# A change to a kernel

A Trainium2 kernel in raw Bass. Each change is traced through the code before it is run; then its result is given, and at the end why.

## The inputs

The reference program's inputs, by name, type and shape:

~~~text
L0_attn_x: float32 [4, 1024, 256]
L0_attn_miu_x: float32 [1, 1, 256]
L0_attn_lam: float32 [5, 1, 1, 256]
L0_attn_A: float32 [256, 160]
L0_attn_Bp: float32 [5, 32, 256]
L0_attn_td_miu: float32 [1, 1, 256]
L0_attn_tdA: float32 [256, 64]
L0_attn_tdB: float32 [64, 256]
L0_attn_u: float32 [4, 64]
L0_attn_Wk: float32 [256, 256]
L0_attn_Wv: float32 [256, 256]
L0_attn_Wr: float32 [256, 256]
L0_attn_Wo: float32 [256, 256]
L0_attn_Wg1: float32 [256, 160]
L0_attn_Wg2: float32 [160, 256]
L0_attn_gamma: float32 [256]
L0_attn_beta: float32 [256]
L0_ffn_Wr: float32 [256, 8]
L0_ffn_br: float32 [8]
L0_ffn_W1: float32 [8, 256, 512]
L0_ffn_b1: float32 [8, 512]
L0_ffn_W2: float32 [8, 512, 256]
L0_ffn_b2: float32 [8, 256]
~~~

## The kernel

This version passes the check below. Parts that the changes do not touch are left out, as marked.

~~~python
from contextlib import ExitStack
import numpy as np
import concourse.bass as bass
from concourse import mybir
F32 = mybir.dt.float32
F32R = mybir.dt.float32r
I32 = mybir.dt.int32
U32 = mybir.dt.uint32
ALU = mybir.AluOpType
ACT = mybir.ActivationFunctionType
AX = mybir.AxisListType
P = 128
NB, T, C = 4, 1024, 256
TOK = NB * T
CC = C // P
HEAD = 64
H2 = P // HEAD
NT = TOK // P
NCH = T // P
HID, E = 512, 8
HC = HID // P
LORA, NS = 32, 5
GR = NS * LORA
TDR = 64
GROUPS = CC * H2
EPS_LN = 1e-5
EPS_GN = 1e-5 * GROUPS
LEAF = 32
LEVELS = [0, 1, 2, 4, 8, 16]
UB = NB // 2
UN = UB * P
NU = 2 * NCH
FT = (TOK + E * (P - 1)) // P
FPT = FT // (NCH - 1)
MX, TDM, UU, LAM = [CC * n for n in range(4)]
NVEC = LAM + CC * NS
IDN, TRI, ONE = 0, P, 2 * P
NCONST = 3 * P
RANK8 = 0
TILE_AT = RANK8 + E * NT
TILE_NO = TILE_AT + E * NT
IOTA = TILE_NO + FT * (E - 1)
ROW = IOTA + P
SPARE = ROW + NT
NROUTE = SPARE + FT
CODES = NS * TOK
COLS = CC * UN
CHUNK_TOT = sum(COLS // B for B in (1, 2, 4, 8, 16, 32, 64))
NLEV = len(LEVELS)
NPAIR = NLEV + 2
LSTEP = 512 // (CC * UB)
NGROW = 7
NJ = 2 * NB
TC5 = NS * P
CSN, CRN = 64, 64
def seq(u, c):
    return 2 * c + u
def nth(u, c, n):
    return 2 * n + u + 1 if c == 0 else 5 * seq(u, c) + n + 1
def program(nc, io):
    with ExitStack() as ctx:
        def sb(name, shape, dt=F32):
            return ctx.enter_context(nc.sbuf_tensor(name, shape, dt))
        xnT = sb("xnT", [P, CC, NB, T + 1])
        w1 = sb("w1", [P, E * CC * HID])
        w2 = sb("w2", [P, E * HC * C])
        b1c = sb("b1c", [P, E * HC])
        bst = sb("bst", [P, NS, C], F32R)
        tdA = sb("tdA", [P, CC, TDR])
        tdB = sb("tdB", [TDR, C])
        wk, wr, wv, wo = (sb(n, [P, CC, C]) for n in ("wk", "wr", "wv", "wo"))
        wg1 = sb("wg1", [P, CC, GR])
        wg2 = sb("wg2", [P, 2, C])
        vec = sb("vec", [P, NVEC])
        gab = sb("gab", [P, 2, C])
        con = sb("con", [P, NCONST])
        msk = sb("msk", [P, len(LEVELS), LEAF], U32)
        brr = sb("brr", [P, E])
        S = sb("S", [P, 2, UB * CC, P])
        slot = sb("slot", [P, NT], I32)
        place = sb("place", [P, 2, NT], I32)
        placef = sb("placef", [P, 2, NT])
        src_row = sb("src_row", [P, FT], I32)
        dst_row = sb("dst_row", [P, FT], I32)
        spare = sb("spare", [P, FT])
        prob = sb("prob", [P, NT])
        expert = sb("expert", [1, FT], I32)
        small = sb("small", [P, 96])
        cd = sb("cd", [P, 2, NS, UN])
        mix = sb("mix", [P, 3, CC, UB, P])
        ba = sb("ba", [P, CC, UB, P])
        R = sb("R", [P, 2, CC, UB, P])
        K = sb("K", [P, 2, CC, UB, P])
        D = sb("D", [P, 2, 2 * CC * UN])
        V = sb("V", [P, 2, UB, C])
        tg = sb("tg", [P, 2, 2, UN])
        tw = sb("tw", [TDR, UN])
        AT = sb("AT", [P, 2, H2, CC, UB, P])
        AP_ = sb("AP_", [P, H2, CC, UB, LEAF])
        Ku = sb("Ku", [P, CC, UB, P])
        sq = sb("sq", [P, UB, C])
        yn = sb("yn", [P, UB, C])
        z = sb("z", [P, UB, C])
        Kt, zT = yn, sq
        res = sb("res", [P, 2, UB, C])
        xs = sb("xs", [P, 2, C])
        xsT = sb("xsT", [P, CC, P])
        hs = sb("hs", [P, HID])
        hsT = sb("hsT", [P, HC, P])
        ys = sb("ys", [P, 2, C])
        b2t = sb("b2t", [P, 2, C])
        gn2 = sb("gn2", [P, 2, UB * GROUPS])
        gv, gy = (gn2[:, n, :] for n in range(2))
        PS = [ctx.enter_context(nc.psum_tensor(f"PS{n}", [P, 512], F32)) for n in range(4)]
        YB = ctx.enter_context(nc.psum_tensor("YB", [P, 1024], F32))
        G = PS[0:2]
        FA, FB = PS[2], PS[3]
        LL = ctx.enter_context(nc.psum_tensor("LL", [P, 1024], F32))
        L = [LL[:, 0:512], LL[:, 512:1024]]
        pairs = LL[:, :].rearrange("p (g n) -> p g n", n=LSTEP)
        Y, BB = YB[:, 0:512], YB[:, 512:1024]
        xn_d = nc.dram_tensor("xn_d", [1 + TOK, C], F32, kind="Internal").ap()
        ys_d = nc.dram_tensor("ys_d", [1 + TOK + FT * P, C], F32, kind="Internal").ap()
        cdh_d = nc.dram_tensor("cdh_d", [LORA, CODES], F32, kind="Internal").ap()
        cdl_d = nc.dram_tensor("cdl_d", [LORA, CODES], F32, kind="Internal").ap()
        at_d = nc.dram_tensor("at_d", [TOK, C], F32, kind="Internal").ap()
        s = {n: ctx.enter_context(nc.semaphore("s_" + n)) for n in (
            "c1 c2 w x0 x1 x2 x3 x4 x5 x6 x7 xk ch0 ch1 cl0 cl1 z_pool omx bn ag ve rs nm xna xnd tr tc sc lg xx hm h hi lo "
            "ls bst wvc ew1 ew2 "
            "step exp cnt slot ohp inv srow drow ex "
            "cr0 cr1 "
            "ba mm m x tA tw tB d km k vm v rm r gm tg "
            "ku lev a gr big spread "
            "kT kt y sq S_dec sm S_new gg va gv gy yg ym yb z zt zc om res0 res1 o st0 st1 "
            "xs0 xs1 b20 b21 fxt fx fhm fhc fht fh fym fy ys0 ys1 "
            "fg0 fg1 fg2 fg3 fa0 fa1 fa2 fa3 fs fl out").split()}
        def cvec(col, cc):
            return vec[:, col + cc:col + cc + 1]
        def flat(a):
            return a.rearrange("p b n -> p (b n)")
        def flat4(a):
            return a.rearrange("p c b n -> p (c b n)")
        def heads(a):
            return a.rearrange("p (g i) -> p g i", i=HEAD)
        def bcast(a, n):
            return a.rearrange("p (g o) -> p g o", o=1).broadcast_to([a.shape[0], a.shape[1], n])
        ident = con[:, IDN:IDN + P]
        aT = AT[:, 0].rearrange("p h c b n -> p (h c b n)")
# ... lines 149 to 174 left out
        def xrow(j, shift):
            return xnT[:, :, j // 2, 512 * (j % 2) + shift:512 * (j % 2) + shift + 512]
        def moments_of(j):
            h = j % 2
            return (small[:, 64 * h:64 * h + 24].rearrange("p (t k) -> p t k", t=4),
                    small[:, 24 + 12 * h:32 + 12 * h].rearrange("p (t k) -> p t k", t=4),
                    small[:, 32 + 12 * h:36 + 12 * h], small[:, 88 + 4 * h:92 + 4 * h])
        def pair_of(j):
            return G if j % 2 == 0 else [FA, FB]
        def kept(d, j, t):
            return d[:, TC5 * (4 * j + t):TC5 * (4 * j + t + 1)]
        def xunit(u, c, shift):
            return xnT[:, :, UB * u:UB * (u + 1), c * P + shift:c * P + shift + P]
        def mixture(u, c, n):
            if (u, c) == (1, 0):
                return (yn, z, sq)[n % 3][:, :, :].rearrange("p b n -> p (b n)").rearrange("p (c b n) -> p c b n", c=CC, b=UB)
            return mix[:, n % 3, :, :, :]
        def mixed_in(u, c, n, cc):
            return mixture(u, c, n)[:, cc, :, :].rearrange("p b n -> p (b n)")
        def steps(u, c):
            if (u, c) == (1, 0):
                return xs[:, :, :].rearrange("p t c -> p (t c)").rearrange("p (c b n) -> p c b n", c=CC, b=UB)
            return ba[:, :, :, :]
        def totals(u, B):
            at = 0 if B == 1 else sum(COLS // b for b in (1, 2, 4, 8, 16, 32, 64) if b < B)
            return D[:, u, at:at + COLS // B]
        USE = {n: i for i, n in enumerate(("m0", "m1", "tw", "m2", "d", "k", "m3", "v", "m4", "r", "tg"))}
        def bank(u, c, name):
            return [FA, FB][USE[name] % 2] if (u, c) == (1, 0) else G[(USE[name] + u) % 2]
        def setup_done(eng):
            eng.wait_ge(s["sc"], NJ)
            eng.wait_ge(s["hm"], NJ)
            eng.wait_ge(s["h"], NJ)
            eng.wait_ge(s["hi"], NJ)
            eng.wait_ge(s["lo"], NJ)
            eng.wait_ge(s["ls"], 1)
        def tensor_program(pe):
            def ln_transpose(j):
                pe.wait_ge(s["xna"], j + 1)
                pe.wait_ge(s["xnd"], j + 1)
                if j == 0:
                    pe.wait_ge(s["c1"], 80)
                elif j > 1:
                    pe.wait_ge(s["sc"], j - 1)
                for cc in range(CC):
                    for t in range(4):
                        i1 = pe.transpose(pair_of(j)[cc][:, P * t:P * (t + 1)], xtok[:, 4 * j + t, cc * P:(cc + 1) * P], ident)
                i1.then_inc(s["tr"])
            def ln_logits(j):
                pe.wait_ge(s["tc"], j + 1)
                for t in range(4):
                    n = 4 * j + t
                    for cc in range(CC):
                        i1 = pe.matmul(L[0][:, n * E:(n + 1) * E], xrow(j, 1)[:, cc, t * P:(t + 1) * P], wrt[:, cc, :], start=(cc == 0), stop=(cc == 1))
                i1.then_inc(s["lg"])
            def ln_codes(j):
                pe.wait_ge(s["xx"], j + 1)
                if j:
                    pe.wait_ge(s["h"], j)
                for g in range(NS):
                    for cc in range(CC):
                        for t in range(4):
                            i1 = pe.matmul(YB[LORA * t:LORA * (t + 1), g * P:(g + 1) * P], wA[:, cc, LORA * g:LORA * (g + 1)],
                                           xxb[j % 2][:, cc, t * P:(t + 1) * P], start=(cc == 0), stop=(cc == 1), tile_position=(0, LORA * t))
                i1.then_inc(s["hm"])
            def counts():
                oh = flat(res[:, 0, :, :])[:, 256:512]
                pe.wait_ge(s["step"], 8)
                pe.matmul(FA[:, 0:NT * E], con[:, TRI:TRI + P], oh, start=True, stop=True)
                pe.matmul(FB[:, 0:NT * E], con[:, ONE:ONE + P], oh, start=True, stop=True).then_inc(s["cnt"])
            def rows_of_tiles(g):
                pe.wait_ge(s["slot"], 6)
                pe.wait_ge(s["ohp"], g + 1)
                for t in range(8 * g, 8 * g + 8):
                    i1 = pe.matmul(Y[:, 0:FT], at_row[:, t, :], at_tile[:, t, :], start=(t == 0), stop=(t == NT - 1))
                if g == 3:
                    i1.then_inc(s["inv"])
            def mixed(u, c, n):
                q = seq(u, c)
                if n == 0:
                    pe.wait_ge(s[f"cr{u}"], CRN * (c + 1))
                    if q > 1:
                        pe.wait_ge(s["r"], q)
                    elif q:
                        pe.wait_ge(s["step"], 9)
                elif n == 1:
                    if q > 1:
                        pe.wait_ge(s["tg"], q)
                elif n == 2:
                    pe.wait_ge(s["m"], nth(u, c, 1))
                elif n == 3:
                    pe.wait_ge(s["d"], q + 1)
                else:
                    pe.wait_ge(s["m"], nth(u, c, 3))
                bk = bank(u, c, f"m{n}")
                for cc in range(CC):
                    i1 = pe.matmul(bk[:, cc * UN:(cc + 1) * UN], bst[:, n, cc * P:(cc + 1) * P], cd[:, u, n, :].bitcast(F32R), start=True, stop=True)
                i1.then_inc(s["mm"])
            def decay_down(u, c):
                q = seq(u, c)
                pe.wait_ge(s["x"], nth(u, c, 0))
                pe.wait_ge(s["m"], nth(u, c, 0))
                bk = bank(u, c, "tw")
                for cc in range(CC):
                    i1 = pe.matmul(bk[0:TDR, 0:UN], tdA[:, cc, :], mixed_in(u, c, 0, cc), start=(cc == 0), stop=(cc == 1))
                i1.then_inc(s["tA"])
            def decay_up(u, c):
                q = seq(u, c)
                pe.wait_ge(s["tw"], q + 1)
                bk = bank(u, c, "d")
                for cc in range(CC):
                    i1 = pe.matmul(bk[:, cc * UN:(cc + 1) * UN], tdB[:, cc * P:(cc + 1) * P], tw[:, :], start=True, stop=True)
                i1.then_inc(s["tB"])
            def project(u, c, name, w, n):
                for co in range(CC):
                    for cc in range(CC):
                        i1 = pe.matmul(bank(u, c, name)[:, co * UN:(co + 1) * UN], w[:, cc, co * P:(co + 1) * P], mixed_in(u, c, n, cc), start=(cc == 0), stop=(cc == 1))
                return i1
            def key(u, c):
                q = seq(u, c)
                pe.wait_ge(s["x"], nth(u, c, 1))
                pe.wait_ge(s["m"], nth(u, c, 2))
                project(u, c, "k", wk, 1).then_inc(s["km"])
            def value(u, c):
                q = seq(u, c)
                pe.wait_ge(s["x"], nth(u, c, 2))
                pe.wait_ge(s["k"], q + 1)
                bk = bank(u, c, "v")
                for b in range(UB):
                    for cc in range(CC):
                        i1 = pe.matmul(bk[:, b * C:(b + 1) * C], mixture(u, c, 2)[:, cc, b, :], wv[:, cc, :], start=(cc == 0), stop=(cc == 1))
                i1.then_inc(s["vm"])
            def receptance(u, c):
                q = seq(u, c)
                pe.wait_ge(s["x"], nth(u, c, 3))
                pe.wait_ge(s["v"], q + 1)
                project(u, c, "r", wr, 3).then_inc(s["rm"])
            def gate_down(u, c):
                q = seq(u, c)
                pe.wait_ge(s["x"], nth(u, c, 4))
                pe.wait_ge(s["m"], nth(u, c, 4))
                bk = bank(u, c, "tg")
                for k, (m0, m1) in enumerate(((0, P), (P, GR))):
                    for cc in range(CC):
                        i1 = pe.matmul(bk[0:m1 - m0, k * UN:(k + 1) * UN], wg1[:, cc, m0:m1], mixed_in(u, c, 4, cc), start=(cc == 0), stop=(cc == 1))
                i1.then_inc(s["gm"])
            def level(u, c, li):
# ... lines 322 to 332 left out
                for cc in range(CC):
                    for b in range(UB):
                        for k in range(P // LEAF):
                            at = slice(LEAF * k, LEAF * (k + 1))
                            for h in range(H2):
                                rows = slice(HEAD * h, HEAD * (h + 1))
                                now = R[rows, u, cc, b, at]
                                if li:
                                    B = LEVELS[li]
# ... lines 342 to 361 left out
            def key_back(u, c):
                q = seq(u, c)
                pe.wait_ge(s["gr"], NGROW * (q + 1))
                if q:
                    pe.wait_ge(s["o"], q)
                for b in range(UB):
                    for cc in range(CC):
                        i1 = pe.transpose(BB[:, b * C + cc * P:b * C + (cc + 1) * P], K[:, u, cc, b, :], ident)
                i1.then_inc(s["kT"])
# ... lines 371 to 389 left out
            def state(u, c):
                pe.wait_ge(s["kt"], seq(u, c) + 1)
                for b in range(UB):
                    for cc in range(CC):
                        for h in range(H2):
                            g = b * CC + cc
                            i1 = pe.matmul(BB[HEAD * h:HEAD * (h + 1), g * HEAD:(g + 1) * HEAD],
                                           Kt[:, b, cc * P + HEAD * h:cc * P + HEAD * (h + 1)], V[:, u, b, cc * P + h * HEAD:cc * P + (h + 1) * HEAD],
                                           start=True, stop=True, tile_position=(0, HEAD * h))
                i1.then_inc(s["sm"])
            def gate_up(u, c):
                q = seq(u, c)
                pe.wait_ge(s["tg"], q + 1)
                pe.wait_ge(s["S_new"], q + 1)
                for b in range(UB):
                    pe.matmul(BB[:, b * C:(b + 1) * C], tg[:, u, 0, b * P:(b + 1) * P], wg2[:, 0, :], start=True, stop=False)
                    i1 = pe.matmul(BB[:, b * C:(b + 1) * C], tg[0:GR - P, u, 1, b * P:(b + 1) * P], wg2[0:GR - P, 1, :], start=False, stop=True)
                i1.then_inc(s["gg"])
            def gated_back(u, c):
                pe.wait_ge(s["z"], seq(u, c) + 1)
                for b in range(UB):
                    for cc in range(CC):
                        i1 = pe.transpose(Y[:, b * C + cc * P:b * C + (cc + 1) * P], z[:, b, cc * P:(cc + 1) * P], ident)
                i1.then_inc(s["zt"])
            def output(u, c):
                pe.wait_ge(s["zc"], seq(u, c) + 1)
                for b in range(UB):
                    for cc in range(CC):
                        i1 = pe.matmul(BB[:, b * C:(b + 1) * C], zT[:, b, cc * P:(cc + 1) * P], wo[:, cc, :], start=(cc == 0), stop=(cc == 1))
                i1.then_inc(s["om"])
            number = {}
            def tokens(f):
                pe.wait_ge(s[f"xs{f % 2}"], 16 * (f // 2 + 1))
                if f == 0:
                    pe.wait_ge(s["ex"], 1)
                    pe.wait_ge(s["r"], 2)
                    pe.wait_ge(s["tg"], 2)
                else:
                    pe.wait_ge(s["fh"], f)
                for cc in range(CC):
                    i1 = pe.transpose(FA[:, cc * P:(cc + 1) * P], xs[:, f % 2, cc * P:(cc + 1) * P], ident)
                i1.then_inc(s["fxt"])
                number[f] = pe.value_load(expert[0:1, f:f + 1], min_val=0, max_val=E - 1)
            def hidden(f):
                pe.wait_ge(s["fx"], f + 1)
                if f:
                    pe.wait_ge(s["fy"], f)
                else:
                    pe.wait_ge(s["ew1"], 144)
                for cc in range(CC):
                    i1 = pe.matmul(FB[:, :], xsT[:, cc, :], w1[:, bass.ds(number[f] * (CC * HID) + cc * HID, HID)], start=(cc == 0), stop=(cc == 1))
                i1.then_inc(s["fhm"])
            def hidden_back(f):
                pe.wait_ge(s["fhc"], f + 1)
                for k in range(HC):
                    i1 = pe.transpose(FA[:, k * P:(k + 1) * P], hs[:, k * P:(k + 1) * P], ident)
                i1.then_inc(s["fht"])
            def down(f):
                pe.wait_ge(s["fh"], f + 1)
                if f == 0:
                    pe.wait_ge(s["ew2"], 128)
                for k in range(HC):
                    i1 = pe.matmul(FB[:, 0:C], hsT[:, k, :], w2[:, bass.ds(number[f] * (HC * C) + k * C, C)], start=(k == 0), stop=(k == HC - 1))
                i1.then_inc(s["fym"])
            for j in range(NJ + 1):
                if j < NJ:
                    ln_transpose(j)
                if j:
                    ln_logits(j - 1)
                    ln_codes(j - 1)
            counts()
            setup_done(pe)
            pe.wait_ge(s["bst"], 1)
            pe.wait_ge(s["w"], 192)
            mixed(0, 0, 0)
            mixed(1, 0, 0)
            mixed(0, 0, 1)
            mixed(1, 0, 1)
            decay_down(0, 0)
            decay_down(1, 0)
            mixed(0, 0, 2)
            decay_up(0, 0)
            rows_of_tiles(0)
            mixed(1, 0, 2)
            decay_up(1, 0)
            key(0, 0)
            rows_of_tiles(1)
            mixed(0, 0, 3)
            key(1, 0)
            rows_of_tiles(2)
            mixed(1, 0, 3)
            pe.wait_ge(s["wvc"], 1)
            value(0, 0)
            rows_of_tiles(3)
            mixed(0, 0, 4)
            receptance(0, 0)
            pe.wait_ge(s["z_pool"], 4)
            level(0, 0, 0)
# ... lines 488 to 612 left out
        def vector_program(dve):
# ... lines 614 to 627 left out
            def normalise(j):
                st, mv, rs, nm = moments_of(j)
                dve.wait_ge(s["rs"], j + 1)
                dve.scalar_tensor_tensor(nm, mv[:, :, 0], -1.0, rs, ALU.mult, ALU.mult).then_inc(s["nm"])
                for t in (2, 3):
                    i1 = dve.tensor_scalar(xtok[:, 4 * j + t, :], xall[:, 4 * j + t, :], mv[:, t, 0:1], rs[:, t:t + 1], ALU.subtract, ALU.mult)
                i1.then_inc(s["xnd"])
            def shifted(j):
                dve.wait_ge(s["tc"], j + 1)
                dve.wait_ge(s["sc"], j + 1)
                for cc in range(CC):
                    i1 = dve.scalar_tensor_tensor(xxb[j % 2][:, cc, :], xrow(j, 0)[:, cc, :], cvec(MX, cc), xxb[j % 2][:, cc, :], ALU.mult, ALU.add)
                i1.then_inc(s["xx"])
            def low_codes(j):
                dve.wait_ge(s["hi"], j + 1)
                if j > 1:
                    dve.wait_ge(s[f"cl{j % 2}"], CSN * (j // 2))
                dve.tensor_tensor(codes_l[j % 2].bitcast(F32R), codes_f[j % 2], codes_h[j % 2], ALU.subtract).then_inc(s["lo"])
            def logits():
                dve.wait_ge(s["lg"], NJ)
                dve.tensor_tensor(Lg, L[0][:, 0:NT * E].rearrange("p (t e) -> p t e", e=E),
                                  brr[:, :].rearrange("p (o e) -> p o e", o=1).broadcast_to([P, NT, E]), ALU.add).then_inc(s["ls"])
            def weights():
                dve.wait_ge(s["c2"], 80)
                dve.tensor_copy(bst[:, :, :], braw).then_inc(s["step"])
                dve.wait_ge(s["step"], 1)
                at = slice(2 * LORA, 4 * LORA)
                dve.tensor_tensor(bst[at, :, :], braw[at, :, :], bst[at, :, :].bitcast(F32), ALU.subtract).then_inc(s["bst"])
            def centred():
                mwv = small[:, 48:56]
                wv3 = wv[:, :, :].rearrange("p c (h i) -> p (c h) i", i=HEAD)
                dve.wait_ge(s["w"], 192)
                dve.tensor_reduce(mwv, wv3, AX.X, ALU.add).then_inc(s["step"])
                dve.wait_ge(s["step"], 2)
                dve.tensor_scalar(mwv, mwv, 1.0 / HEAD, None, ALU.mult).then_inc(s["step"])
                dve.wait_ge(s["step"], 3)
                dve.tensor_tensor(wv3, wv3, bcast(mwv, HEAD), ALU.subtract).then_inc(s["wvc"])
            def area(n):
                return flat(res[:, n // 2, :, :])[:, 256 * (n % 2):256 * (n % 2) + 256].rearrange("p (t e) -> p t e", e=E)
            ex, oh, pre, tot = (area(n) for n in range(4))
            Lg = lgs.rearrange("p (t e) -> p t e", e=E)
            m1 = small[:, 0:NT]
            tl, en = small[:, 32:40], small[:, 40:48]
            rank8 = rout[:, RANK8:RANK8 + NT * E].rearrange("p (t e) -> p t e", e=E)
            def step(n, i1):
                i1.then_inc(s["step"])
                dve.wait_ge(s["step"], n)
# ... lines 675 to 694 left out
            def totals_of_tiles():
                dve.wait_ge(s["cnt"], 1)
                dve.tensor_copy(pre, FA[:, 0:NT * E].rearrange("p (t e) -> p t e", e=E))
                step(9, dve.tensor_copy(tot, FB[:, 0:NT * E].rearrange("p (t e) -> p t e", e=E)))
                for e in range(E):
                    i1 = dve.tensor_tensor_scan(ex[:, :, e], tot[:, :, e], tot[:, :, e], 0.0, ALU.add, ALU.bypass)
                step(10, i1)
            def tiles_of_experts():
                cnt = ex[:, NT - 1, :]
                cmp = lgs.rearrange("p (e j) -> p e j", e=E)
                tile_at = rout[:, TILE_AT:TILE_AT + E * NT].rearrange("p (e j) -> p e j", e=E)
                step(11, dve.tensor_tensor(cmp, bcast(cnt, NT), tile_at, ALU.is_gt))
                step(12, dve.tensor_reduce(tl, cmp, AX.X, ALU.add))
                step(13, dve.tensor_tensor_scan(en, tl, tl, 0.0, ALU.add, ALU.bypass))
                step(14, dve.tensor_tensor(tl, en, tl, ALU.subtract))
                step(15, dve.tensor_scalar(tl, tl, float(P), None, ALU.mult))
            def places():
                step(16, dve.tensor_tensor(pre, pre, ex, ALU.add))
                step(17, dve.tensor_tensor(pre, pre, tot, ALU.subtract))
                step(18, dve.tensor_tensor(pre, pre, tl.rearrange("p (o e) -> p o e", o=1).broadcast_to([P, NT, E]), ALU.add))
            def slots():
                step(19, dve.tensor_tensor(pre, pre, oh, ALU.mult))
                step(20, dve.tensor_reduce(m1, pre, AX.X, ALU.add))
                dve.tensor_copy(slot[:, :], m1).then_inc(s["slot"])
# ... lines 719 to 730 left out
            def at_rows(g):
                iota = rout[:, IOTA:IOTA + P].rearrange("p (o n) -> p o n", o=1).broadcast_to([P, 8, P])
                dve.tensor_tensor(at_row[:, 8 * g:8 * g + 8, :], iota, bcast(placef[:, 1, 8 * g:8 * g + 8], P), ALU.is_equal).then_inc(s["ohp"])
            def rows_of_tiles():
                dve.wait_ge(s["inv"], 1)
                dve.tensor_copy(src_row[:, :], Y[:, 0:FT]).then_inc(s["srow"])
                dve.scalar_tensor_tensor(spare[:, :], Y[:, 0:FT], 0.0, rout[:, SPARE:SPARE + FT], ALU.is_equal, ALU.mult).then_inc(s["drow"])
                dve.wait_ge(s["drow"], 1)
                dve.tensor_tensor(dst_row[:, :], spare[:, :], Y[:, 0:FT], ALU.add).then_inc(s["drow"])
            def experts_of_tiles():
                tno = rout[0:1, TILE_NO:TILE_NO + FT * (E - 1)].rearrange("p (j e) -> p j e", e=E - 1)
                w2c = flat(res[0:1, 1, :, :])[:, 0:FT * (E - 1)].rearrange("p (j e) -> p j e", e=E - 1)
                ef = small[0:1, 0:FT]
                dve.wait_ge(s["slot"], 1)
                step(21, dve.tensor_tensor(w2c, tno, en[0:1, 0:E - 1].rearrange("p (o e) -> p o e", o=1).broadcast_to([1, FT, E - 1]), ALU.is_ge))
                step(22, dve.tensor_reduce(ef, w2c, AX.X, ALU.add))
                dve.tensor_copy(expert[:, :], ef).then_inc(s["ex"])
            def difference(u, c):
                q = seq(u, c)
                dve.tensor_tensor(steps(u, c), xunit(u, c, 0), xunit(u, c, 1), ALU.subtract).then_inc(s["ba"])
            def mixed(u, c, n):
                q = seq(u, c)
                dve.wait_ge(s["mm"], nth(u, c, n))
                dve.wait_ge(s["ba"], q + 1)
                if n == 0:
                    if q > 1:
                        dve.wait_ge(s["rm"], q)
                elif n == 1:
                    if q > 1:
                        dve.wait_ge(s["gm"], q)
                elif n == 2:
                    if q > 1:
                        dve.wait_ge(s["vm"], q)
                elif n == 3:
                    dve.wait_ge(s["tA"], q + 1)
                else:
                    dve.wait_ge(s["km"], q + 1)
                bk = bank(u, c, f"m{n}")
                for cc in range(CC):
                    i1 = dve.scalar_tensor_tensor(
                        mixed_in(u, c, n, cc), bk[:, cc * UN:(cc + 1) * UN], cvec(LAM + CC * n, cc),
                        steps(u, c)[:, cc, :, :].rearrange("p b n -> p (b n)"), ALU.add, ALU.mult)
                i1.then_inc(s["m"])
            def added(u, c, n):
                dve.wait_ge(s["m"], nth(u, c, n))
                buf = mixture(u, c, n)
                dve.tensor_tensor(buf, buf, xunit(u, c, 1), ALU.add).then_inc(s["x"])
            def key(u, c):
                q = seq(u, c)
                dve.wait_ge(s["km"], q + 1)
                dve.wait_ge(s["d"], q + 1)
                if q > 1:
                    dve.wait_ge(s["kT"], q - 1)
                dve.scalar_tensor_tensor(flat4(K[:, u]), D[:, u, 0:COLS], 1.0, bank(u, c, "k")[:, :], ALU.min, ALU.mult).then_inc(s["k"])
            def level(u, c, li):
                q = seq(u, c)
# ... lines 787 to 795 left out
                else:
                    B = LEVELS[li]
# ... lines 798 to 801 left out
            def grow(u, c, B, i):
# ... lines 803 to 807 left out
                if B >= 32:
                    dve.wait_ge(s["lev"], NPAIR * q + NLEV + (1 if B == 32 else 2))
                if B == 64 and q > 1:
                    dve.wait_ge(s["S_dec"], q - 1)
# ... lines 812 to 818 left out
            def levels(u, c, *of):
                for li in of:
                    level(u, c, li)
                    if li:
                        grow(u, c, LEVELS[li], li - 1)
            def decay_state(u, c):
                q = seq(u, c)
                dve.wait_ge(s["y"], q + 1)
                dve.wait_ge(s["gr"], NGROW * (q + 1))
                tot_ = D[:, u, CHUNK_TOT:CHUNK_TOT + CC * UB]
                for h in range(H2):
                    rows = slice(HEAD * h, HEAD * (h + 1))
                    Sh = S[rows, u, :, HEAD * h:HEAD * (h + 1)].rearrange("p (b c) i -> p c b i", b=UB)
                    for cc in range(CC):
                        i1 = dve.tensor_tensor(Sh[:, cc], Sh[:, cc], bcast(tot_[rows, cc * UB:(cc + 1) * UB], HEAD), ALU.mult)
                i1.then_inc(s["S_dec"])
            def add_state(u, c):
                q = seq(u, c)
                dve.wait_ge(s["sm"], q + 1)
                dve.wait_ge(s["S_dec"], q + 1)
                for h in range(H2):
                    rows = slice(HEAD * h, HEAD * (h + 1))
                    Sh = S[rows, u, :, HEAD * h:HEAD * (h + 1)]
                    i1 = dve.tensor_tensor(Sh, Sh, heads(BB[rows, 0:UB * CC * HEAD]), ALU.add)
                i1.then_inc(s["S_new"])
            def variance(u, c):
                q = seq(u, c)
                dve.wait_ge(s["sq"], q + 1)
                dve.tensor_reduce(gv, heads(flat(sq)), AX.X, ALU.add).then_inc(s["va"])
                dve.wait_ge(s["va"], q + 1)
                dve.tensor_scalar(gv, gv, 1.0 / HEAD, EPS_GN, ALU.mult, ALU.add).then_inc(s["gv"])
            def normed(u, c):
                q = seq(u, c)
                dve.wait_ge(s["gy"], q + 1)
                dve.wait_ge(s["sm"], q + 1)
                dve.tensor_tensor(heads(flat(yn)), heads(Y[:, :]), bcast(gy, HEAD), ALU.mult).then_inc(s["yg"])
            def affine(u, c):
                q = seq(u, c)
                dve.wait_ge(s["yg"], q + 1)
                dve.tensor_tensor(yn[:, :, :], yn[:, :, :], gab[:, 0:1, :].broadcast_to([P, UB, C]), ALU.mult).then_inc(s["ym"])
                dve.wait_ge(s["ym"], q + 1)
                dve.tensor_tensor(yn[:, :, :], yn[:, :, :], gab[:, 1:2, :].broadcast_to([P, UB, C]), ALU.add).then_inc(s["yb"])
            def gated(u, c):
                q = seq(u, c)
                dve.wait_ge(s["gg"], q + 1)
                dve.wait_ge(s["yb"], q + 1)
                dve.tensor_tensor(flat(z), flat(yn), BB[:, :], ALU.mult).then_inc(s["z"])
            def out(u, c):
                dve.wait_ge(s["om"], seq(u, c) + 1)
                dve.wait_ge(s[f"res{u}"], 16 * (c + 1))
                r2 = flat(res[:, u, :, :])
                dve.tensor_tensor(r2, r2, BB[:, :], ALU.add).then_inc(s["o"])
            def expert_out(f):
                dve.wait_ge(s["fym"], f + 1)
                dve.wait_ge(s[f"b2{f % 2}"], 16 * (f // 2 + 1))
                if f > 1:
                    dve.wait_ge(s[f"ys{f % 2}"], 16 * (f // 2))
                dve.tensor_tensor(ys[:, f % 2, :], FB[:, 0:C], b2t[:, f % 2, :], ALU.add).then_inc(s["fy"])
            def sums(b, ks):
                dve.wait_ge(s[f"fa{b}"], 16)
                dve.wait_ge(s[f"fg{b}"], 16)
                for k in ks:
                    n = b * NCH + k
                    i1 = dve.scalar_tensor_tensor(fa[:, b, k, :], fg[:, b, k, :], prob[:, n:n + 1], fa[:, b, k, :], ALU.mult, ALU.add)
                return i1
# ... lines 884 to 1044 left out
        def scalar_program(act):
            def normalise(j):
                st, mv, rs, nm = moments_of(j)
                act.wait_ge(s["nm"], j + 1)
                for t in range(2):
                    i1 = act.activation(xtok[:, 4 * j + t, :], xall[:, 4 * j + t, :], ACT.Identity, bias=nm[:, t:t + 1], scale=rs[:, t:t + 1])
                i1.then_inc(s["xna"])
            def columns(j):
                act.wait_ge(s["tr"], j + 1)
                for cc in range(CC):
                    i1 = act.activation(xrow(j, 1)[:, cc, :], pair_of(j)[cc][:, :], ACT.Copy)
                i1.then_inc(s["tc"])
                if j > 1:
                    act.wait_ge(s["hm"], j - 1)
                for cc in range(CC):
                    i1 = act.activation(xxb[j % 2][:, cc, :], pair_of(j)[cc][:, :], ACT.Copy, scale=omx[:, cc:cc + 1])
                i1.then_inc(s["sc"])
            def codes(j):
                act.wait_ge(s["hm"], j + 1)
                if j > 1:
                    act.wait_ge(s["lo"], j - 1)
                act.activation(codes_f[j % 2].rearrange("p (t g) -> p t g", g=NS), YB[:, 0:TC5].rearrange("p (g t) -> p t g", g=NS), ACT.Tanh).then_inc(s["h"])
                act.wait_ge(s["h"], j + 1)
                if j > 1:
                    act.wait_ge(s[f"ch{j % 2}"], CSN * (j // 2))
                act.activation(codes_h[j % 2].bitcast(F32R), codes_f[j % 2], ACT.Copy).then_inc(s["hi"])
            def exponentials():
                ex = flat(res[:, 0, :, :])[:, 0:256]
                act.wait_ge(s["step"], 5)
                act.activation(ex, ex, ACT.Exp).then_inc(s["exp"])
            def decay_down(u, c):
                q = seq(u, c)
                act.wait_ge(s["tA"], q + 1)
                if q:
                    act.wait_ge(s["tB"], q)
                act.activation(tw[:, :], bank(u, c, "tw")[0:TDR, 0:UN], ACT.Tanh).then_inc(s["tw"])
            def decay(u, c):
                q = seq(u, c)
                act.wait_ge(s["tB"], q + 1)
                if q > 1:
                    act.wait_ge(s["gr"], NGROW * (q - 2) + 1)
                for cc in range(CC):
                    i1 = act.activation(D[:, u, cc * UN:(cc + 1) * UN], bank(u, c, "d")[:, cc * UN:(cc + 1) * UN], ACT.Exp, bias=cvec(TDM, cc))
                i1.then_inc(s["d"])
            def value(u, c):
                q = seq(u, c)
                act.wait_ge(s["vm"], q + 1)
                if q > 1:
                    act.wait_ge(s["sm"], q - 1)
                act.activation(flat(V[:, u, :, :]), bank(u, c, "v")[:, :], ACT.Copy).then_inc(s["v"])
            def receptance(u, c):
                q = seq(u, c)
                act.wait_ge(s["rm"], q + 1)
                if q > 1:
                    act.wait_ge(s["y"], q - 1)
                act.activation(flat4(R[:, u]), bank(u, c, "r")[:, :], ACT.Copy).then_inc(s["r"])
            def gate_down(u, c):
                q = seq(u, c)
                act.wait_ge(s["gm"], q + 1)
                if q > 1:
                    act.wait_ge(s["gg"], q - 1)
                for k, rows in enumerate((P, GR - P)):
                    i1 = act.activation(tg[0:rows, u, k, :], bank(u, c, "tg")[0:rows, k * UN:(k + 1) * UN], ACT.Tanh)
                i1.then_inc(s["tg"])
            def bonus(u, c):
                q = seq(u, c)
                act.wait_ge(s["k"], q + 1)
                if q:
                    act.wait_ge(s["lev"], NPAIR * (q - 1) + 1)
                for cc in range(CC):
                    i1 = act.activation(Ku[:, cc, :, :].rearrange("p b n -> p (b n)"), K[:, u, cc, :, :].rearrange("p b n -> p (b n)"),
                                        ACT.Copy, scale=cvec(UU, cc))
                i1.then_inc(s["ku"])
            def block(u, c, B):
                q = seq(u, c)
                act.wait_ge(s["lev"], NPAIR * q + NLEV + (1 if B == 32 else 2))
                if q > 1:
                    act.wait_ge(s["y"], q - 1)
                for s0 in range(0, P, 2 * B):
                    i1 = act.activation(AT[s0:s0 + B, u, :, :, :, s0 + B:s0 + 2 * B].rearrange("p h c b n -> p (h c b) n"),
                                        pairs[s0:s0 + B, :, 0:B], ACT.Copy)
                i1.then_inc(s["big"])
            def spread(u, c):
                act.wait_ge(s["a"], NLEV * (seq(u, c) + 1))
                for k in range(P // LEAF):
                    at = slice(LEAF * k, LEAF * (k + 1))
                    i1 = act.activation(AT[at, u, :, :, :, at].rearrange("p h c b n -> p (h c b) n"),
                                        AP_[at, :, :, :, :].rearrange("p h c b n -> p (h c b) n"), ACT.Copy)
                i1.then_inc(s["spread"])
            def key_back(u, c):
                q = seq(u, c)
                act.wait_ge(s["kT"], q + 1)
                if q:
                    act.wait_ge(s["z"], q)
                else:
                    act.wait_ge(s["gm"], 2)
                act.activation(flat(Kt), BB[:, :], ACT.Copy).then_inc(s["kt"])
            def squares(u, c):
                q = seq(u, c)
                act.wait_ge(s["y"], q + 1)
                if q:
                    act.wait_ge(s["om"], q)
                act.activation(flat(sq), Y[:, :], ACT.Square).then_inc(s["sq"])
            def gated_back(u, c):
                act.wait_ge(s["zt"], seq(u, c) + 1)
                act.activation(flat(zT), Y[:, :], ACT.Copy).then_inc(s["zc"])
            number = {}
            def tokens(f):
                act.wait_ge(s["fxt"], f + 1)
                if f:
                    act.wait_ge(s["fhm"], f)
                act.activation(xsT[:, :, :].rearrange("p c n -> p (c n)"), FA[:, 0:C], ACT.Copy).then_inc(s["fx"])
                number[f] = act.value_load(expert[0:1, f:f + 1], min_val=0, max_val=E - 1)
            def hidden(f):
                act.wait_ge(s["fhm"], f + 1)
                if f:
                    act.wait_ge(s["fht"], f)
                act.activation(hs[:, :], FB[:, :], ACT.Copy).then_inc(s["fhc"])
            def rectified(f):
                act.wait_ge(s["fht"], f + 1)
                if f:
                    act.wait_ge(s["fym"], f)
                for k in range(HC):
                    i1 = act.activation(hsT[:, k, :], FA[:, k * P:(k + 1) * P], ACT.Relu, bias=b1c[:, bass.ds(number[f] * HC + k, 1)])
                i1.then_inc(s["fh"])
            for dst, src in ((con[:, :], io["con"]), (vec[:, :], io["vec"]), (brr[:, :], io["br"].partition_broadcast(P)),
                             (wrt, io["Wr"].rearrange("(c p) n -> p c n", p=P)),
                             (wA, io["A"].rearrange("(c p) n -> p c n", p=P))):
                act.dma_start(dst, src).then_inc(s["c1"], 16)
            for q in range(4):
                act.dma_start(braw[LORA * q:LORA * (q + 1), :, :], io["Bp"].rearrange("s r c -> r s c")).then_inc(s["c2"], 16)
            act.dma_start(rout, io["rout"]).then_inc(s["c2"], 16)
            act.wait_ge(s["c1"], 80)
            act.wait_ge(s["omx"], 1)
            for j in range(NJ + 2):
                if j < NJ:
                    normalise(j)
                if j > 1:
                    codes(j - 2)
                if j < NJ:
                    columns(j)
            j = NJ - 1
            act.wait_ge(s["hi"], NJ)
            for t in range(4):
                act.dma_start(kept(cdh_d, j, t), codes_h[j % 2][LORA * t:LORA * (t + 1), :]).then_inc(s[f"ch{j % 2}"], 16)
            setup_done(act)
            exponentials()
            act.wait_ge(s["w"], 192)
            decay_down(0, 0)
            decay_down(1, 0)
            decay(0, 0)
            decay(1, 0)
            bonus(0, 0)
            act.wait_ge(s["bst"], 1)
            value(0, 0)
            receptance(0, 0)
            value(1, 0)
            receptance(1, 0)
            gate_down(0, 0)
            gate_down(1, 0)
# ... lines 1205 to 1275 left out
        def gpsimd_program(pool):
            def inverse_deviation(j):
                rs = moments_of(j)[2]
                pool.wait_ge(s["ve"], j + 1)
                pool.tensor_tensor(rs, rs, mhalf[:, 0:1].broadcast_to([P, 4]), ALU.pow).then_inc(s["rs"])
            def difference(u, c):
                pool.wait_ge(s["m"], nth(u, c, 0) - 1)
                pool.tensor_tensor(ba[:, :, :, :], xunit(u, c, 0), xunit(u, c, 1), ALU.subtract).then_inc(s["ba"])
            def deviation(u, c):
                pool.wait_ge(s["gv"], seq(u, c) + 1)
                pool.tensor_tensor(gy, gv, mhalf[:, 0:1].broadcast_to([P, UB * GROUPS]), ALU.pow).then_inc(s["gy"])
            def tokens(f):
                if f == 0:
                    pool.wait_ge(s["srow"], 1)
                    pool.wait_ge(s["xk"], 16 * (NJ + 1))
                if f > 1:
                    pool.wait_ge(s["fxt"], f - 1)
                else:
                    pool.wait_ge(s["m"], nth(1, 0, 4))
                pool.indirect_dma_start(xs[:, f % 2, :], None, xn_d, bass.IndirectOffsetOnAxis(src_row[:, f:f + 1], 0)).then_inc(s[f"xs{f % 2}"], 16)
            def expert_rows(f):
                if f == 0:
                    pool.wait_ge(s["drow"], 2)
                pool.wait_ge(s["fy"], f + 1)
                pool.indirect_dma_start(ys_d, bass.IndirectOffsetOnAxis(dst_row[:, f:f + 1], 0), ys[:, f % 2, :], None).then_inc(s[f"ys{f % 2}"], 16)
            def affine(u, c):
                q = seq(u, c)
                pool.wait_ge(s["yg"], q + 1)
                pool.tensor_tensor(yn[:, :, :], yn[:, :, :], gab[:, 0:1, :].broadcast_to([P, UB, C]), ALU.mult).then_inc(s["ym"])
                pool.wait_ge(s["ym"], q + 1)
                pool.tensor_tensor(yn[:, :, :], yn[:, :, :], gab[:, 1:2, :].broadcast_to([P, UB, C]), ALU.add).then_inc(s["yb"])
# ... lines 1307 to 1350 left out
        def sync_program(sp):
            def load(j):
                sp.dma_start(xall[:, 4 * j:4 * j + 4, :], xdr[j, :, :, :]).then_inc(s[f"x{j}"], 16)
            def keep_codes(j):
                if j < NJ - 1:
                    sp.wait_ge(s["hi"], j + 1)
                    for t in range(4):
                        sp.dma_start(kept(cdh_d, j, t), codes_h[j % 2][LORA * t:LORA * (t + 1), :]).then_inc(s[f"ch{j % 2}"], 16)
                sp.wait_ge(s["lo"], j + 1)
                for t in range(4):
                    sp.dma_start(kept(cdl_d, j, t), codes_l[j % 2][LORA * t:LORA * (t + 1), :]).then_inc(s[f"cl{j % 2}"], 16)
            def codes(u, c):
                q = seq(u, c)
                if c:
                    sp.wait_ge(s["mm"], nth(u, c - 1, 4))
                for k in range(4):
                    src = (cdl_d if k % 2 else cdh_d).rearrange("r (s b t) -> r s b t", s=NS, b=NB)
                    sp.dma_start(cd[LORA * k:LORA * (k + 1), u, :, :].rearrange("r s (b n) -> r s b n", b=UB),
                                 src[:, :, UB * u:UB * (u + 1), c * P:(c + 1) * P]).then_inc(s[f"cr{u}"], 16)
            def rows(u, c):
                if c:
                    sp.wait_ge(s[f"st{u}"], 16 * c)
                sp.dma_start(res[:, u, :, :], xres[c, u, :, :, :]).then_inc(s[f"res{u}"], 16)
            def store(u, c):
                sp.wait_ge(s["o"], seq(u, c) + 1)
                sp.dma_start(aout[c, u, :, :, :], res[:, u, :, :]).then_inc(s[f"st{u}"], 16)
            def bias(f):
                if f > 1:
                    sp.wait_ge(s["fy"], f - 1)
                e = sp.value_load(expert[0:1, f:f + 1], min_val=0, max_val=E - 1)
                sp.dma_start(b2t[:, f % 2, :], io["b2"][bass.ds(e * C, C)].partition_broadcast(P)).then_inc(s[f"b2{f % 2}"], 16)
            sp.wait_ge(s["z_pool"], 2)
            for j in range(NJ):
                load(j)
            for dst, src in (
                    (tdA[:, :, :], io["tdA"].rearrange("(c p) n -> p c n", p=P)), (tdB[:, :], io["tdB"]),
                    (wk[:, :, :], io["WkT"].rearrange("(c p) n -> p c n", p=P)),
                    (wv[:, :, :], io["WvT"].rearrange("(c p) n -> p c n", p=P)),
                    (wr[:, :, :], io["WrT"].rearrange("(c p) n -> p c n", p=P)),
                    (wg1[:, :, :], io["Wg1"].rearrange("(c p) n -> p c n", p=P)),
                    (wo[:, :, :], io["WoT"].rearrange("(c p) n -> p c n", p=P)),
                    (wg2[:, 0, :], io["Wg2"][0:P, :]), (wg2[0:GR - P, 1, :], io["Wg2"][P:GR, :]),
                    (gab[:, 0, :], io["gamma"].partition_broadcast(P)), (gab[:, 1, :], io["beta"].partition_broadcast(P)),
                    (msk[:, :, :], io["msk"])):
                sp.dma_start(dst, src).then_inc(s["w"], 16)
            sp.dma_start(xn_d[0:1, :], hsT[0:1, 0:CC, :]).then_inc(s["xk"], 16)
            for j in range(NJ):
                sp.wait_ge(s["xna"], j + 1)
# ... lines 1399 to 1405 left out
            codes(1, 0)
            sp.dma_start(b1c[:, :], io["b1c"]).then_inc(s["ew1"], 16)
            sp.wait_ge(s["xk"], 16 * (NJ + 1))
            sp.wait_ge(s["tr"], NJ)
            for e in range(E):
                sp.dma_start(w2[:, e * HC * C:(e + 1) * HC * C].rearrange("p (c n) -> p c n", c=HC),
                             io["W2"][e].rearrange("(c p) n -> p c n", p=P)).then_inc(s["ew2"], 16)
            sp.wait_ge(s["inv"], 1)
            for e in range(E):
                sp.dma_start(w1[:, e * CC * HID:(e + 1) * CC * HID].rearrange("p (c n) -> p c n", c=CC),
                             io["W1"][e].rearrange("(c p) n -> p c n", p=P)).then_inc(s["ew1"], 16)
            codes(0, 1)
            sp.wait_ge(s["ex"], 1)
# ... lines 1419 to 1461 left out
def constants():
# ... lines 1463 to 1468 left out
    rout[:, RANK8:RANK8 + NT * E] = np.tile(E - np.arange(E), NT)
    rout[:, TILE_AT:TILE_AT + E * NT] = np.tile(P * np.arange(NT), E)
# ... lines 1471 to 1477 left out
        at = (s == t) if B == 0 else (s // (2 * B) == t // (2 * B)) & (s % (2 * B) < B) & (t % (2 * B) >= B)
        msk[:, n, 0:LEAF if B == 0 else LEAF // 2] = at if B == 0 else at.reshape(P, -1, 2, B)[:, :, 1].reshape(P, LEAF // 2)
    return con, rout, msk
def kernel(**inp):
# ... lines 1482 to 1497 left out
    io = {k: nc.dram_tensor(f"in_{k}", v.shape, mybir.dt.from_np(v.dtype), kind="ExternalInput").ap()
          for k, v in arrays.items()}
    io["out"] = nc.dram_tensor("out", (TOK, C), F32, kind="ExternalOutput").ap()
# ... lines 1501 to 1504 left out
~~~

## The check

Each version is built for the chip and then run in the instruction-level simulator with its race detector on. The run must end, and the outputs must be finite and agree with the reference within bounds. A version can fail by a data race, a semaphore race, a deadlock, NaN or inf, wrong values, a read of memory that it has not written, or a refusal by the build. The simulator fills memory that was never written with NaN and refuses most reads of bytes that still belong to an earlier tile. The race detector takes semaphore waits and drains, with what follows from them, as order. Queue order serves between TensorE's matmuls and transposes, except in the row-tile case below; on another engine it does not order a compute instruction's write after an earlier compute instruction's read, whatever the distance. It also counts as data races, when nothing orders them, two engines on one PSUM bank and 32-partition quadrant, reads included; two matmuls from different row tiles of one tiling mode into one bank and quadrant; and two Pool instructions in which different Q7 cores both read or both write the same 16 partitions, the cores being counted from each operand's start partition. A wait on an engine's compute instruction covers its earlier compute instructions. Most reads of SBUF or PSUM bytes last written under another tensor's name are refused, padding included.

## Change 1, to the kernel above

~~~diff
--- before.py
+++ after.py
@@ -67,7 +67,7 @@
         b1c = sb("b1c", [P, E * HC])
         bst = sb("bst", [P, NS, C], F32R)
         tdA = sb("tdA", [P, CC, TDR])
-        tdB = sb("tdB", [TDR, C])
+        tdB = sb("tdB", [UB * TDR, C])
         wk, wr, wv, wo = (sb(n, [P, CC, C]) for n in ("wk", "wr", "wv", "wo"))
         wg1 = sb("wg1", [P, CC, GR])
         wg2 = sb("wg2", [P, 2, C])
@@ -94,7 +94,7 @@
         D = sb("D", [P, 2, 2 * CC * UN])
         V = sb("V", [P, 2, UB, C])
         tg = sb("tg", [P, 2, 2, UN])
-        tw = sb("tw", [TDR, UN])
+        tw = sb("tw", [UB * TDR, P])
         AT = sb("AT", [P, 2, H2, CC, UB, P])
         AP_ = sb("AP_", [P, H2, CC, UB, LEAF])
         Ku = sb("Ku", [P, CC, UB, P])
@@ -111,10 +111,11 @@
         b2t = sb("b2t", [P, 2, C])
         gn2 = sb("gn2", [P, 2, UB * GROUPS])
         gv, gy = (gn2[:, n, :] for n in range(2))
-        PS = [ctx.enter_context(nc.psum_tensor(f"PS{n}", [P, 512], F32)) for n in range(4)]
+        G2 = ctx.enter_context(nc.psum_tensor("G2", [P, 1024], F32))
+        F2 = ctx.enter_context(nc.psum_tensor("F2", [P, 1024], F32))
         YB = ctx.enter_context(nc.psum_tensor("YB", [P, 1024], F32))
-        G = PS[0:2]
-        FA, FB = PS[2], PS[3]
+        G = [G2[:, 0:512], G2[:, 512:1024]]
+        FA, FB = F2[:, 0:512], F2[:, 512:1024]
         LL = ctx.enter_context(nc.psum_tensor("LL", [P, 1024], F32))
         L = [LL[:, 0:512], LL[:, 512:1024]]
         pairs = LL[:, :].rearrange("p (g n) -> p g n", n=LSTEP)
@@ -201,6 +202,8 @@
         USE = {n: i for i, n in enumerate(("m0", "m1", "tw", "m2", "d", "k", "m3", "v", "m4", "r", "tg"))}
         def bank(u, c, name):
             return [FA, FB][USE[name] % 2] if (u, c) == (1, 0) else G[(USE[name] + u) % 2]
+        def both(u, c):
+            return (F2 if (u, c) == (1, 0) else G2)[:, :].rearrange("p (b n) -> p b n", b=UB)
         def setup_done(eng):
             eng.wait_ge(s["sc"], NJ)
             eng.wait_ge(s["hm"], NJ)
@@ -276,14 +279,19 @@
                 pe.wait_ge(s["m"], nth(u, c, 0))
                 bk = bank(u, c, "tw")
                 for cc in range(CC):
-                    i1 = pe.matmul(bk[0:TDR, 0:UN], tdA[:, cc, :], mixed_in(u, c, 0, cc), start=(cc == 0), stop=(cc == 1))
+                    for b in range(UB):
+                        i1 = pe.matmul(bk[TDR * b:TDR * (b + 1), 0:P], tdA[:, cc, :], mixed_in(u, c, 0, cc)[:, b * P:(b + 1) * P],
+                                       start=(cc == 0), stop=(cc == 1), tile_position=(0, TDR * b))
                 i1.then_inc(s["tA"])
             def decay_up(u, c):
                 q = seq(u, c)
                 pe.wait_ge(s["tw"], q + 1)
-                bk = bank(u, c, "d")
+                pe.wait_ge(s["m"], nth(u, c, 2))
                 for cc in range(CC):
-                    i1 = pe.matmul(bk[:, cc * UN:(cc + 1) * UN], tdB[:, cc * P:(cc + 1) * P], tw[:, :], start=True, stop=True)
+                    for b in range(UB):
+                        rows = slice(TDR * b, TDR * (b + 1))
+                        i1 = pe.matmul(both(u, c)[:, b, cc * P:(cc + 1) * P], tdB[rows, cc * P:(cc + 1) * P], tw[rows, :],
+                                       start=True, stop=True, tile_position=(TDR * b, 0))
                 i1.then_inc(s["tB"])
             def project(u, c, name, w, n):
                 for co in range(CC):
@@ -293,7 +301,7 @@
             def key(u, c):
                 q = seq(u, c)
                 pe.wait_ge(s["x"], nth(u, c, 1))
-                pe.wait_ge(s["m"], nth(u, c, 2))
+                pe.wait_ge(s["d"], q + 1)
                 project(u, c, "k", wk, 1).then_inc(s["km"])
             def value(u, c):
                 q = seq(u, c)
@@ -460,7 +468,7 @@
             counts()
             setup_done(pe)
             pe.wait_ge(s["bst"], 1)
-            pe.wait_ge(s["w"], 192)
+            pe.wait_ge(s["w"], 208)
             mixed(0, 0, 0)
             mixed(1, 0, 0)
             mixed(0, 0, 1)
@@ -471,8 +479,8 @@
             decay_up(0, 0)
             rows_of_tiles(0)
             mixed(1, 0, 2)
+            key(0, 0)
             decay_up(1, 0)
-            key(0, 0)
             rows_of_tiles(1)
             mixed(0, 0, 3)
             key(1, 0)
@@ -656,7 +664,7 @@
             def centred():
                 mwv = small[:, 48:56]
                 wv3 = wv[:, :, :].rearrange("p c (h i) -> p (c h) i", i=HEAD)
-                dve.wait_ge(s["w"], 192)
+                dve.wait_ge(s["w"], 208)
                 dve.tensor_reduce(mwv, wv3, AX.X, ALU.add).then_inc(s["step"])
                 dve.wait_ge(s["step"], 2)
                 dve.tensor_scalar(mwv, mwv, 1.0 / HEAD, None, ALU.mult).then_inc(s["step"])
@@ -1077,14 +1085,15 @@
                 act.wait_ge(s["tA"], q + 1)
                 if q:
                     act.wait_ge(s["tB"], q)
-                act.activation(tw[:, :], bank(u, c, "tw")[0:TDR, 0:UN], ACT.Tanh).then_inc(s["tw"])
+                act.activation(tw[:, :], bank(u, c, "tw")[:, 0:P], ACT.Tanh).then_inc(s["tw"])
             def decay(u, c):
                 q = seq(u, c)
                 act.wait_ge(s["tB"], q + 1)
                 if q > 1:
                     act.wait_ge(s["gr"], NGROW * (q - 2) + 1)
                 for cc in range(CC):
-                    i1 = act.activation(D[:, u, cc * UN:(cc + 1) * UN], bank(u, c, "d")[:, cc * UN:(cc + 1) * UN], ACT.Exp, bias=cvec(TDM, cc))
+                    i1 = act.activation(D[:, u, cc * UN:(cc + 1) * UN].rearrange("p (b n) -> p b n", b=UB), both(u, c)[:, :, cc * P:(cc + 1) * P],
+                                        ACT.Exp, bias=cvec(TDM, cc))
                 i1.then_inc(s["d"])
             def value(u, c):
                 q = seq(u, c)
@@ -1189,7 +1198,7 @@
                 act.dma_start(kept(cdh_d, j, t), codes_h[j % 2][LORA * t:LORA * (t + 1), :]).then_inc(s[f"ch{j % 2}"], 16)
             setup_done(act)
             exponentials()
-            act.wait_ge(s["w"], 192)
+            act.wait_ge(s["w"], 208)
             decay_down(0, 0)
             decay_down(1, 0)
             decay(0, 0)
@@ -1383,7 +1392,7 @@
             for j in range(NJ):
                 load(j)
             for dst, src in (
-                    (tdA[:, :, :], io["tdA"].rearrange("(c p) n -> p c n", p=P)), (tdB[:, :], io["tdB"]),
+                    (tdA[:, :, :], io["tdA"].rearrange("(c p) n -> p c n", p=P)), *((tdB[TDR * b:TDR * (b + 1), :], io["tdB"]) for b in range(UB)),
                     (wk[:, :, :], io["WkT"].rearrange("(c p) n -> p c n", p=P)),
                     (wv[:, :, :], io["WvT"].rearrange("(c p) n -> p c n", p=P)),
                     (wr[:, :, :], io["WrT"].rearrange("(c p) n -> p c n", p=P)),
~~~

### Trace

1. Hunks in order.
 - `tdB` becomes [128, 256]; `tw` becomes [128, 128].
 - PSUM `PS0..PS3` become `G2` and `F2`, two banks each. `G`, `FA` and `FB` are slices of them.
 - `both(u, c)` views a pair as [P, 2, 512].
 - `decay_down` writes partitions 64b.. of the tw bank, columns 0:128, with column tiles.
 - `decay_up` gains a wait on `m`, uses row tiles 0 and 64, and writes both banks.
 - `key` on TensorE waits `d` instead of `m`.
 - The `w` waits go from 192 to 208 in three places.
 - `key(0, 0)` moves ahead of `decay_up(1, 0)`.
 - ScalarE's tanh and exp take the new shapes, and one `tdB` load becomes two.

2. Space and names. `tdB` keeps 1024 bytes per partition and `tw` falls from 1024 to 512. PSUM is 2+2+2+2 = 8 banks, as 4+2+2 was. Each [P, 1024] F32 tensor is 4 KiB, so column 512 starts a bank. `FA`, `FB` and `G` are always reached through the two new tensors, so writer and reader share a name in the printed lines. `Y` and `L` were already slices of this kind and are indexed and rearranged the same way. Whether an unseen line still names `PS` cannot be told.

3. Loads. The list holds tdA, tdB twice, wk, wv, wr, wg1, wo, wg2 twice, gab twice and msk: 13 transfers, 13·16 = 208. All three printed waits ask for 208, the full total, so every load has landed. Rows 0:64 and 64:128 of `tdB` are each written from `io["tdB"]` before the first read.

4. Is `decay_down` legal, and does one start flag disturb the other half? The stationary operand `tdA[:, cc, :]` is 128 by 64. The moving one is the 128 columns of one b, and the output is 64 partitions at 0 or 64, matching tile_position (0, 0) or (0, 64). The order is cc0b0 start, cc0b1 start, cc1b0, cc1b1. On the Trainium skill's PSUM page, `first_mm` clears a bank only over the quadrants written. Here b0 owns quadrants 0-1 and b1 owns 2-3, so neither clears the other's bits. Both use the full row range, so they are not different row tiles, and different column tiles may share a bank on disjoint partitions. This is sound.

5. The tanh reads [128, 128] and fills `tw` with partition 64b+r = code r of batch b. All 128 input partitions were written. For q=1 it waits `tB` ≥ 1, so `decay_up(0, 0)` has read `tw` before the overwrite.

6. `decay_up` uses `tdB[rows]` as [64, 128] and `tw[rows]` as [64, 128], both starting at partition 64b. This matches row tile (64b, 0). Do two row tiles meet in one bank? The output is `both(u, c)[:, b, ...]`: b=0 goes to the first bank, b=1 to the second. The four trips are (cc0,b0) bank 0 columns 0:128, (cc0,b1) bank 1 columns 0:128, (cc1,b0) bank 0 columns 128:256, (cc1,b1) bank 1 columns 128:256. A bank therefore sees only one row tile. The second start clears bits but not data, and nothing accumulates afterwards. The increment sits on the last matmul, and a wait on it covers the earlier ones.

7. Who held those banks before? For (0,0): m0 G0, m1 G1, tw G0, m2 G1. The tw reader is closed by `tw` ≥ 1. The m2 reader is VectorE, closed by the new `pe.wait_ge(s["m"], nth(u, c, 2))` = 5. For (1,0): tw in FA with `tw` ≥ 2, m2 in FB with `m` ≥ 6. The full-height m2 writes are covered by this wait too. The reader waited on `mm`, so the chain orders them.

8. Who uses the banks after? `key(0, 0)` writes G1 after `d` ≥ 1, and `mixed(0, 0, 3)` writes G0 after `d` ≥ 1. `key(1, 0)` writes FB after `d` ≥ 2, and `mixed(1, 0, 3)` writes FA after `d` ≥ 2. Between `decay_up(0, 0)` and `key(0, 0)` come only `rows_of_tiles(0)` in Y and `mixed(1, 0, 2)` in FB. During `decay(1, 0)` TensorE touches Y and G0 until its `d` wait. No other engine is left on the two banks ScalarE reads. The removed `m` wait in `key` is kept by the same queue's earlier `decay_up` wait.

9. Values. ScalarE reads `both[:, :, cc*P:(cc+1)*P]` as [P, b, n] and writes the D range, split "(b n)": same shape, same order as the old 256 columns. The bias is still the channel block cc. One instruction reads two banks, which the Trainium skill's advanced page allows on trn2.

10. Deadlock in the first chunk? TensorE: mm reaches 5 at `mixed(0, 0, 2)`, then it waits `tw` ≥ 1 and `m` ≥ 5. VectorE's fifth `m` needs mm 5 and `ba`, both earlier. ScalarE: tw 1; `decay_down(1, 0)` needs tA 2 and tB 1, both available; then `decay(0, 0)` gives d 1. `key(0, 0)` proceeds, with x ≥ 3 from earlier mixes. Next `decay_up(1, 0)` waits tw 2 and m 6, with mm 6 issued before `key(0, 0)`. Even if VectorE does its `key(0, 0)` before the sixth `m`, km 1 is already ahead in TensorE's queue. No cycle appears in the printed lines.

11. Second chunk. Both units use G2. (0,1) has waited r ≥ 2 and `tg` ≥ 2 by its m1; (1,1) has waited r ≥ 3 and tg ≥ 3. So G1's r and G0's tg readers are finished before `decay_up`. The waits at `decay_up` are m ≥ 13 and m ≥ 18, with tw ≥ 3 and 4. Experts keep F2, which no second-chunk `both` touches. The order of calls there is left out: a `key` ahead of its `decay_up`, or a ScalarE wait between tanh and exp on something TensorE issues after `key`, would hang. Neither is shown.

12. Does moving `key(0, 0)` release anything early? km 1 no longer implies `decay_up(1, 0)`. VectorE's k then writes K of unit 0, which that matmul does not read; `tw` reuse is guarded by `tB`. `rows_of_tiles(0)` still precedes km 1.

13. Weighing: no printed fault was found. The riskiest new access is `decay_up` writing the second bank just after VectorE read m2 from it, closed by `pe.wait_ge(s["m"], nth(u, c, 2))`. The later writer is closed by `key`'s `d` wait. The residue is the unseen second-chunk order, where a hang would come first. The forecast is a pass.

Verdict before the run: it passes the check (chance of passing: 82 in 100).

### Result

The version passed the check. It also gave the right result on a Trainium2 chip.

## Why change 1 passed

A near version failed with a data race:

~~~text
PsumBankConflict: PSUM bank conflict (core 0): PE WRITE(PS0) and the earlier PE WRITE(PS0) both use PSUM bank 0, partitions 0-31, and nothing orders them: the earlier instruction is PE instruction #469 and engine PE is only synchronized with PE instructions through #462. PSUM collision: two Tensor Engine matmuls from different row tiles (stationary operands at SBUF partitions 0 and 64, tiling mode 64x128) write the same PSUM bank quadrant (partitions 0-127 and 0-127) without ordering. The PE array runs different row tiles of one tiling mode concurrently; on trn2 this is NRT error 1004 (PSUM_COLLISION) at 4 or more fp32 columns per matmul and silently wrong sums at 1-2 columns.
[cut]
~~~

From that version to this one (the hunks that bear on the fault; one other is left out):

~~~diff
--- before.py
+++ after.py
@@ -112,8 +112,9 @@
         gn2 = sb("gn2", [P, 2, UB * GROUPS])
         gv, gy = (gn2[:, n, :] for n in range(2))
-        PS = [ctx.enter_context(nc.psum_tensor(f"PS{n}", [P, 512], F32)) for n in range(4)]
+        G2 = ctx.enter_context(nc.psum_tensor("G2", [P, 1024], F32))
+        F2 = ctx.enter_context(nc.psum_tensor("F2", [P, 1024], F32))
         YB = ctx.enter_context(nc.psum_tensor("YB", [P, 1024], F32))
-        G = PS[0:2]
-        FA, FB = PS[2], PS[3]
+        G = [G2[:, 0:512], G2[:, 512:1024]]
+        FA, FB = F2[:, 0:512], F2[:, 512:1024]
         LL = ctx.enter_context(nc.psum_tensor("LL", [P, 1024], F32))
         L = [LL[:, 0:512], LL[:, 512:1024]]
@@ -202,4 +203,6 @@
         def bank(u, c, name):
             return [FA, FB][USE[name] % 2] if (u, c) == (1, 0) else G[(USE[name] + u) % 2]
+        def both(u, c):
+            return (F2 if (u, c) == (1, 0) else G2)[:, :].rearrange("p (b n) -> p b n", b=UB)
         def setup_done(eng):
             eng.wait_ge(s["sc"], NJ)
@@ -284,9 +287,9 @@
                 q = seq(u, c)
                 pe.wait_ge(s["tw"], q + 1)
-                bk = bank(u, c, "d")
+                pe.wait_ge(s["m"], nth(u, c, 2))
                 for cc in range(CC):
                     for b in range(UB):
                         rows = slice(TDR * b, TDR * (b + 1))
-                        i1 = pe.matmul(bk[:, cc * UN + b * P:cc * UN + (b + 1) * P], tdB[rows, cc * P:(cc + 1) * P], tw[rows, :],
+                        i1 = pe.matmul(both(u, c)[:, b, cc * P:(cc + 1) * P], tdB[rows, cc * P:(cc + 1) * P], tw[rows, :],
                                        start=True, stop=True, tile_position=(TDR * b, 0))
                 i1.then_inc(s["tB"])
@@ -299,5 +302,5 @@
                 q = seq(u, c)
                 pe.wait_ge(s["x"], nth(u, c, 1))
-                pe.wait_ge(s["m"], nth(u, c, 2))
+                pe.wait_ge(s["d"], q + 1)
                 project(u, c, "k", wk, 1).then_inc(s["km"])
             def value(u, c):
@@ -1090,5 +1093,6 @@
                     act.wait_ge(s["gr"], NGROW * (q - 2) + 1)
                 for cc in range(CC):
-                    i1 = act.activation(D[:, u, cc * UN:(cc + 1) * UN], bank(u, c, "d")[:, cc * UN:(cc + 1) * UN], ACT.Exp, bias=cvec(TDM, cc))
+                    i1 = act.activation(D[:, u, cc * UN:(cc + 1) * UN].rearrange("p (b n) -> p b n", b=UB), both(u, c)[:, :, cc * P:(cc + 1) * P],
+                                        ACT.Exp, bias=cvec(TDM, cc))
                 i1.then_inc(s["d"])
             def value(u, c):
~~~

The riskiest place is `decay_up`. Its matmuls contract 64 rows each, with `tile_position=(TDR * b, 0)`, so b=0 and b=1 are different row tiles that the PE array runs concurrently. The deciding rule stands in the message and on the Trainium skill's PSUM page: two row tiles of one tiling mode must not write one bank and quadrant unordered. Disjoint columns do not help.

In the near version all four outputs went to `bk[:, cc * UN + b * P:...]`, one bank. For (0, 0), "d" has USE 4, so the bank is `G[0]`, which is PS0, the tensor named. The message gives stationary partitions 0 and 64; the pair is likely b=0 and b=1 of one `decay_up`, with nothing between them. Here `both(u, c)[:, b, ...]` sends b=0 to the first bank and b=1 to the second.

The bank added to the output, the one that "d" alone did not use, held m2, read by VectorE. It is the second bank of the pair for (0, 0), (1, 0) and (0, 1), but for (1, 1) m2 has USE 3, so it is `G[0]`, the first. `pe.wait_ge(s["m"], nth(u, c, 2))` (5, 6, 13, 18) orders that read and the full-height m2 matmuls before it. Afterwards `pe.wait_ge(s["d"], q + 1)` in `key` keeps the key projection off that same bank until ScalarE's exp has read it. Dropping either wait was not run.

The trace in hindsight. Step 6 decided it, running the four trips and finding one row tile per bank; steps 7 and 8 closed the added bank's earlier reader and later writer for the first chunk. Step 13 calls that bank the second one, which does not hold for (1, 1), where it is `G[0]`; the same two waits cover it. Recounted: 13 loads make 208, the `m` waits are 5, 6, 13 and 18, and PSUM stays at 8 banks. Steps 2 and 11 rested on left-out lines: whether any still names `PS`, and the order of calls in the second chunk. The pass settles both for this version: it built and ended without a hang. The chip run also gave the right result.

To carry over. When a matmul is split into row tiles that may run together, check that each row tile writes its own PSUM bank, then check who last read and who next writes every bank added to the output.
